# A change to a kernel

A Trainium2 kernel in raw Bass. Each change is traced through the code before it is run; then its result is given, and at the end why.

## The inputs

From the reference program:

~~~python
kernel_name = 'mk_adj_preln_d1_adj_r2_38cd06'
_drawn_inputs = setup_inputs
def setup_inputs(seed: int=0):
    np.random.seed(seed)
    _w = jnp.asarray
    def _rec_inputs():
        import jax
        import jax.numpy as jnp
        _gk = jax.random.key(seed)
        x = 7.22e-05 + 1 * jax.random.normal(jax.random.fold_in(_gk, 1), (128, 128, 512), jnp.float32)
        _a = jax.random.bernoulli(jax.random.fold_in(_gk, 2), 0.03125, (128, 128, 128))
        _a = jnp.logical_or(_a, jnp.swapaxes(_a, -1, -2))
        _a = jnp.logical_or(_a, jnp.eye(128, dtype=bool))
        _af = _a.astype(jnp.float32)
        _af = _af * jax.random.uniform(jax.random.fold_in(_gk, 3), (128, 128, 128), jnp.float32, 0.05, 4.42607)
        adj = _af
        return (x, adj)
    x, adj = _rec_inputs()
    def _L0_gnn_setup():
        import jax, jax.numpy as jnp
        import numpy as np
        NUM_HEADS = 16
        key = jax.random.key(seed)
        ks = jax.random.split(key, 7)
        B, N, D = (16, 256, 512)
        return {'x': jax.random.normal(ks[0], (B, N, D), dtype=jnp.float32), 'spatial_encoding': jax.random.normal(ks[1], (B, N, N), dtype=jnp.float32), 'edge_encoding': jax.random.normal(ks[2], (B, N, N), dtype=jnp.float32), 'Wq': jax.random.normal(ks[3], (D, D), dtype=jnp.float32) * D ** (-0.5), 'Wk': jax.random.normal(ks[4], (D, D), dtype=jnp.float32) * D ** (-0.5), 'Wv': jax.random.normal(ks[5], (D, D), dtype=jnp.float32) * D ** (-0.5), 'Wo': jax.random.normal(ks[6], (D, D), dtype=jnp.float32) * D ** (-0.5)}
    _L0_gnn_all = _L0_gnn_setup()
    _L0_gnn_in = {k: v for k, v in _L0_gnn_all.items() if k in ('Wq', 'Wk', 'Wv', 'Wo')}
    del _L0_gnn_all
    return {'x': x, 'adj': adj, 'L0_gnn_Wq': _L0_gnn_in['Wq'], 'L0_gnn_Wk': _L0_gnn_in['Wk'], 'L0_gnn_Wv': _L0_gnn_in['Wv'], 'L0_gnn_Wo': _L0_gnn_in['Wo']}
def setup_inputs(seed=0):
    import zlib
    import numpy as np
    out = dict(_drawn_inputs(seed))
    spreads = {}
    factors = {'L0_gnn_Wq': 2.917, 'L0_gnn_Wk': 2.876}
    for name, (base, spread) in spreads.items():
        noise = np.random.default_rng([zlib.crc32(name.encode()), seed]).standard_normal(out[name].shape)
        drawn = base * np.exp(spread * noise) if base else spread * noise
        out[name] = jnp.asarray(drawn.astype(out[name].dtype))
    for name, factor in factors.items():
        out[name] = (out[name] * factor).astype(out[name].dtype)
    return out
~~~

## The kernel

This version passes the check below. Lines that stand in the diff are not repeated here, as marked.

~~~python
from contextlib import ExitStack
import concourse.bass as bass
from concourse import mybir
ALU = mybir.AluOpType
ACT = mybir.ActivationFunctionType
AX = mybir.AxisListType
F32 = mybir.dt.float32
F32R = mybir.dt.float32r
P = 128
HEADS = 16
BODY = 4
# ... lines 12 to 28 stand in the diff
    @property
    def pair_parity(self):
# ... lines 31 to 37 stand in the diff
    HD = D // HEADS
    KC = D // P
    R = P // HD
# ... lines 41 to 46 stand in the diff
        return ctx.enter_context(nc.sbuf_tensor(name, shape, dt))
    def sem(name):
        return ctx.enter_context(nc.semaphore(name))
    x_of = x.rearrange("(g s) n d -> g s n d", s=BODY)
    adj_of = adj.rearrange("(g s) n m -> g s n m", s=BODY)
    out_of = out.rearrange("(g s) n d -> g s n d", s=BODY)
    with ctx:
        W_NAMES = ("q", "k", "v", "o")
        w_hi = [sb(f"w_hi_{n}", [P, KC, D], F32R) for n in W_NAMES]
        w_lo = [sb(f"w_lo_{n}", [P, KC, D], F32R) for n in W_NAMES]
        xs = sb("xs", [P, 2, BODY, D])
        adjs = sb("adjs", [P, BODY, N])
        adj2 = sb("adj2", [P, 2, N])
        stats = sb("stats", [P, 2, 6])
        moments = sb("moments", [P, 2, 2])
        rstd = sb("rstd", [P, 2, 2])
        hn = sb("hn", [P, 2, D])
        h_hi = [sb(f"h_hi{i}", [P, KC, PAIR], F32R) for i in range(2)]
# ... lines 65 to 90 stand in the diff
        x_in = [sem(f"x_in{i}") for i in range(BODY)]
        adj_in = [sem(f"adj_in{i}") for i in range(BODY)]
        out_done = [sem(f"out_done{i}") for i in range(2)]
        ident_set = sem("ident_set")
        const_set = sem("const_set")
# ... lines 96 to 108 stand in the diff
        stats_done = sem("stats_done")
        moments_done = sem("moments_done")
        h_normed = sem("h_normed")
        biased = sem("biased")
        max_done = sem("max_done")
# ... lines 114 to 128 stand in the diff
                    weight(0)
                    weight(1)
# ... lines 131 to 185 stand in the diff
        def _(pe):
            def product3(dst, hi_l, lo_l, hi_r, lo_r, chunks=range(KC)):
                for k in chunks:
                    pe.matmul(dst, hi_l(k), hi_r(k), start=(k == 0), stop=False)
                    pe.matmul(dst, hi_l(k), lo_r(k), start=False, stop=False)
                    last = pe.matmul(dst, lo_l(k), hi_r(k), start=False, stop=(k == KC - 1))
                return last
# ... lines 193 to 201 stand in the diff
                        rows = slice(HD * r, HD * r + HD)
                        last = pe.matmul(quad[r][:, c, :], qk[rows, b.pair_parity, c, 0, tok],
                                         qk[rows, b.pair_parity, c, 1, tok], start=True, stop=True)
                if KC - 1 in chunks:
                    last.then_inc(scores_ready, 1)
            def qk_chunk(b, half, bank):
                c = 2 * b.parity + half
                hi, lo = h_hi[b.pair_parity], h_lo[b.pair_parity]
                cols = slice(P * c, P * c + P)
                for i in range(2):
                    last = product3(bank[:, i * PAIR:(i + 1) * PAIR],
# ... lines 213 to 295 stand in the diff
            def exponentials(b, groups):
# ... lines 297 to 341 stand in the diff
            def low_weight(i):
                dve.wait_ge(w_high, i + 1)
                nc.vector.tensor_tensor(w_lo[i][:].rearrange("p c n -> p (c n)"), stage[i],
                                        w_hi[i][:].rearrange("p c n -> p (c n)").bitcast(F32),
                                        ALU.subtract).then_inc(w_low, 1)
            def reciprocals(b, part):
                cols = slice(part * HEADS // 2, (part + 1) * HEADS // 2)
                dve.wait_ge(exps, b.count(4, 2 * part + 2))
                nc.vector.reciprocal(inv[:, cols], sums[:, b.parity, cols]).then_inc(inv_done, 1)
            def live_rows_only(b, part):
                cols = slice(part * HEADS // 2, (part + 1) * HEADS // 2)
                if part == 0:
                    dve.wait_ge(abs_done, b.count(1, 1))
                dve.wait_ge(inv_done, b.count(2, part + 1))
# ... lines 356 to 438 stand in the diff
            pool.wait_ge(ident_set, 1)
            nc.gpsimd.affine_select(out=ident[:], in_=ident[:], compare_op=ALU.not_equal, fill=1.0, base=0,
                                    pattern=[[-1, P]], channel_multiplier=1).then_inc(ident_set, 1)
            nc.gpsimd.memset(consts[:, 0:1], EPS).then_inc(const_set, 1)
# ... lines 443 to 449 stand in the diff
                                        ALU.add).then_inc(adj_doubled, 1)
            def normalise(b, groups):
                for r in groups:
# ... lines 453 to 467 stand in the diff
                    nc.gpsimd.tensor_tensor(rstd[:, b.parity, 0:1], moments[:, b.parity, 1:2], consts[:, 0:1],
                                            ALU.add).then_inc(var_eps, 1)
# ... lines 470 to 475 stand in the diff
            steps(pool, step)
_INS = ["x", "adj", "L0_gnn_Wq", "L0_gnn_Wk", "L0_gnn_Wv", "L0_gnn_Wo"]
def kernel(**inputs):
    import numpy as np
    import concourse.bacc as bacc
    from concourse.bass_utils import run_bass_kernel_spmd
    nc = bacc.Bacc("TRN2", target_bir_lowering=False, num_devices=1)
    arrays, args = {}, []
    for name in _INS:
        a = np.asarray(inputs[name])
        a = np.ascontiguousarray(a.T if a.ndim == 2 else a)
        arrays[f"in_{name}"] = a
        args.append(nc.dram_tensor(f"in_{name}", a.shape, mybir.dt.from_np(a.dtype), kind="ExternalInput").ap())
    shape = inputs["x"].shape
    args.append(nc.dram_tensor("out_0", shape, F32, kind="ExternalOutput").ap())
    preln_graph_attention(nc, *args)
    r = run_bass_kernel_spmd(nc, [arrays], core_ids=[0])
    return r.results[0]["out_0"]
~~~

## The check

Each version is built for the chip and then run in the instruction-level simulator with its race detector on. The run must end, and the outputs must be finite and agree with the reference within bounds. A version can fail by a data race, a semaphore race, a deadlock, NaN or inf, wrong values, a read of memory that it has not written, or a refusal by the build. The simulator fills memory that was never written with NaN and refuses most reads of bytes that still belong to an earlier tile. The race detector takes semaphore waits and drains, with what follows from them, as order. Queue order serves between TensorE's matmuls and transposes, except in the row-tile case below; on another engine it does not order a compute instruction's write after an earlier compute instruction's read, whatever the distance. It also counts as data races, when nothing orders them, two engines on one PSUM bank and 32-partition quadrant, reads included; two matmuls from different row tiles of one tiling mode into one bank and quadrant; and two Pool instructions in which different Q7 cores both read or both write the same 16 partitions, the cores being counted from each operand's start partition. A wait on an engine's compute instruction covers its earlier compute instructions. Most reads of SBUF or PSUM bytes last written under another tensor's name are refused, padding included.

## Change 1, to the kernel above

~~~diff
--- before.py
+++ after.py
@@ -12,17 +12,18 @@
 LEAD = 5
 EPS = 1e-5
 class Batch:
-    def __init__(self, group, place):
-        self.group = group + place // BODY
-        self.place = place % BODY
+    def __init__(self, base, offset):
+        self.base, self.offset = base, offset
+        self.ahead, self.place = divmod(offset, BODY)
+        self.group = base + self.ahead
     def __add__(self, k):
-        return Batch(self.group, self.place + k)
+        return Batch(self.base, self.offset + k)
     def __sub__(self, k):
-        return Batch(self.group, self.place - k)
+        return Batch(self.base, self.offset - k)
     def count(self, per_batch, more=0):
-        return self.group * (BODY * per_batch) + (self.place * per_batch + more)
+        return self.base * (BODY * per_batch) + (self.offset * per_batch + more)
     def within(self, n):
-        return not isinstance(self.group, int) or 0 <= BODY * self.group + self.place < n
+        return not isinstance(self.base, int) or 0 <= BODY * self.base + self.offset < n
     @property
     def parity(self):
         return self.place % 2
@@ -31,7 +32,10 @@
         return self.place // 2
     @property
     def of_pair(self):
-        return Batch(self.group, self.place - self.place % 2)
+        return self - self.parity
+    @property
+    def of_group(self):
+        return self - self.place
 def preln_graph_attention(nc, x, adj, wqT, wkT, wvT, woT, out):
     B, N, D = x.shape
     assert N == P and D % P == 0 and B % BODY == 0
@@ -41,6 +45,9 @@
     assert HEADS == R * KC
     SCALE = float(D) ** -0.5
     PAIR = 2 * N
+    BLK = 32
+    Q = N // BLK
+    MOVES = [(i, j) for i in range(Q) for j in range(Q)]
     FIRST, LAST = 1, B // BODY - 2
     ctx = ExitStack()
     def sb(name, shape, dt=F32):
@@ -65,26 +72,28 @@
         h_lo = [sb(f"h_lo{i}", [P, KC, PAIR], F32R) for i in range(2)]
         qk = sb("qk", [P, 2, KC, 2, PAIR])
         vs = sb("vs", [P, BODY, D])
-        a = sb("a", [P, 2, HEADS, N])
-        pr = sb("pr", [P, 2, HEADS, N])
+        a = sb("a", [P, HEADS, N])
+        pr = sb("pr", [P, HEADS, N])
+        blocks = sb("blocks", [P, Q, HEADS, BLK])
+        prT = sb("prT", [P, Q, HEADS, BLK])
         negmax = sb("negmax", [P, 2, HEADS])
         absmax = sb("absmax", [P, 2, HEADS])
         sums = sb("sums", [P, 2, HEADS])
         inv = sb("inv", [P, HEADS])
         inv_live = sb("inv_live", [P, 2, HEADS])
-        prT = sb("prT", [P, R, KC, N])
         o_hi = sb("o_hi", [P, KC, N], F32R)
         o_lo = sb("o_lo", [P, KC, N], F32R)
         y = sb("y", [P, 2, D])
         ident = sb("ident", [P, P])
         consts = sb("consts", [P, 2])
-        stage = [pr[:, 0].rearrange("p h n -> p (h n)"), pr[:, 1].rearrange("p h n -> p (h n)"),
-                 a[:, 1].rearrange("p h n -> p (h n)"), prT[:].rearrange("p r c n -> p (r c n)")]
+        stage = [pr[:].rearrange("p h n -> p (h n)"), a[:].rearrange("p h n -> p (h n)"),
+                 blocks[:].rearrange("p j h n -> p (j h n)"), prT[:].rearrange("p i h n -> p (i h n)")]
         quad = [ctx.enter_context(nc.psum_tensor(f"quad{r}", [P, KC, N], F32)) for r in range(R)]
         bank_a = ctx.enter_context(nc.psum_tensor("bank_a", [P, D], F32))
         bank_b = ctx.enter_context(nc.psum_tensor("bank_b", [P, D], F32))
+        bank_c = ctx.enter_context(nc.psum_tensor("bank_c", [P, D], F32))
         bank_o = ctx.enter_context(nc.psum_tensor("bank_o", [P, KC, N], F32))
-        bank_t = ctx.enter_context(nc.psum_tensor("bank_t", [P, KC, N], F32))
+        bank_t = bank_a[:].rearrange("p (c n) -> p c n", c=KC)
         w_in = [sem(f"w_in{i}") for i in range(4)]
         w_high = sem("w_high")
         w_low = sem("w_low")
@@ -96,13 +105,11 @@
         scores_ready = sem("scores_ready")
         qk_ready = sem("qk_ready")
         v_ready = sem("v_ready")
-        prT_ready = sem("prT_ready")
         oT_ready = sem("oT_ready")
         rows_ready = sem("rows_ready")
         hT_ready = sem("hT_ready")
         qk_saved = sem("qk_saved")
         v_saved = sem("v_saved")
-        prT_saved_act = sem("prT_saved_act")
         oT_high = sem("oT_high")
         hT_high = sem("hT_high")
         exps = sem("exps")
@@ -114,15 +121,18 @@
         abs_done = sem("abs_done")
         inv_done = sem("inv_done")
         inv_live_done = sem("inv_live_done")
-        prT_saved_dve = sem("prT_saved_dve")
+        blocks_turned = sem("blocks_turned")
         oT_low = sem("oT_low")
         hT_low = sem("hT_low")
         y_done = sem("y_done")
+        blocks_moved = sem("blocks_moved")
         adj_doubled = sem("adj_doubled")
         var_eps = sem("var_eps")
         rstd_done = sem("rstd_done")
         normed = sem("normed")
         block = ctx.enter_context(nc.Block())
+        def x_ring(b, halves):
+            return xs[:, halves[b.ahead % 2], b.place, :]
         def steps(eng, step, weight=None):
             for n in range(-LEAD, BODY * FIRST):
                 if weight and n == 2 - LEAD:
@@ -131,55 +141,58 @@
                     weight(2)
                 if weight and n == -1:
                     weight(3)
-                step(Batch(0, n))
+                step(Batch(0, n), (0, 1))
             with eng.Fori(FIRST, LAST, 1) as g:
+                halves = (eng.snap(g % 2), eng.snap(1 - g % 2)) if step.__name__ == "step_x" else None
                 for s in range(BODY):
-                    step(Batch(g, s))
-            for n in range(BODY * LAST, B):
-                step(Batch(0, n))
+                    step(Batch(g, s), halves)
+            for n in range(BODY * LAST, B + 1):
+                step(Batch(0, n), (0, 1))
         @block.sync
         def _(sp):
             def load_weight(i, src):
                 sp.dma_start(stage[i].rearrange("p (c n) -> p c n", c=KC),
                              src.rearrange("(c p) n -> p c n", p=P)).then_inc(w_in[i], 16)
-            def load_x(b, ring_half):
-                sp.dma_start(xs[:, ring_half, b.place, :], x_of[b.group, b.place]).then_inc(x_in[b.place], 16)
+            def load_x(b, halves=(0, 1)):
+                sp.dma_start(x_ring(b, halves), x_of[b.group, b.place]).then_inc(x_in[b.place], 16)
             def load_adj(b):
                 sp.dma_start(adjs[:, b.place, :], adj_of[b.group, b.place]).then_inc(adj_in[b.place], 16)
-            load_x(Batch(0, 0), 0)
-            load_x(Batch(0, 1), 0)
+            load_x(Batch(0, 0))
+            load_x(Batch(0, 1))
             load_weight(0, wqT)
             load_weight(1, wkT)
-            load_x(Batch(0, 2), 0)
-            load_x(Batch(0, 3), 0)
+            load_x(Batch(0, 2))
+            load_x(Batch(0, 3))
             load_weight(2, wvT)
             for n in range(BODY):
                 load_adj(Batch(0, n))
             load_weight(3, woT)
             for n in range(BODY, 2 * BODY):
                 sp.wait_ge(stats_done, n - BODY + 1)
-                load_x(Batch(0, n), 1)
+                load_x(Batch(0, n))
             for n in range(BODY, BODY + 2):
                 sp.wait_ge(adj_doubled, n - BODY + 1)
                 load_adj(Batch(0, n))
-            def step(t, g, here):
-                sp.wait_ge(y_done, t.count(1, 1))
-                sp.dma_start(out_of[t.group, t.place], y[:, t.parity, :]).then_inc(out_done[t.parity], 16)
-                b = t + 2 * BODY
-                if b.within(B):
-                    load_x(b, here)
+            def step_x(t, halves):
+                if t.within(B):
+                    sp.wait_ge(blocks_turned, t.count(2, 2))
+                    if (t - 1).within(B):
+                        sp.wait_ge(oT_ready, t.count(1))
+                    for i, j in MOVES:
+                        sp.dma_start(prT[BLK * j:BLK * j + BLK, i, :, :],
+                                     blocks[BLK * i:BLK * i + BLK, j, :, :]).then_inc(blocks_moved, 16)
+                u = t - 1
+                if u.within(B):
+                    sp.wait_ge(y_done, u.count(1, 1))
+                    sp.dma_start(out_of[u.group, u.place], y[:, u.parity, :]).then_inc(out_done[u.parity], 16)
+                    b = u + 2 * BODY
+                    if b.within(B):
+                        load_x(b, halves)
                 b = t + (BODY + 2)
-                if b.within(B):
+                if t.within(B) and b.within(B):
                     sp.wait_ge(adj_doubled, (b - BODY).count(1, 1))
                     load_adj(b)
-            for n in range(BODY * FIRST):
-                step(Batch(0, n), None, (n // BODY) % 2)
-            with sp.Fori(FIRST, LAST, 1) as g:
-                half = sp.snap(g % 2)
-                for s in range(BODY):
-                    step(Batch(g, s), g, half)
-            for n in range(BODY * LAST, B):
-                step(Batch(0, n), None, (n // BODY) % 2)
+            steps(sp, step_x)
             sp.wait_ge(out_done[0], 16 * (B // 2))
             sp.wait_ge(out_done[1], 16 * (B // 2))
         @block.tensor
@@ -193,9 +206,8 @@
             def scores(b, chunks):
                 if 0 in chunks:
                     pe.wait_ge(qk_saved, b.of_pair.count(2, 4))
-                if 0 in chunks and (b - 2).within(B):
-                    pe.wait_ge(prT_saved_act, (b - 2).count(2, 2))
-                    pe.wait_ge(prT_saved_dve, (b - 2).count(2, 2))
+                if 0 in chunks and (b - 1).within(B):
+                    pe.wait_ge(biased, b.count(4))
                 tok = slice(b.parity * N, b.parity * N + N)
                 for c in chunks:
                     for r in range(R):
@@ -213,83 +225,63 @@
                                     lambda k: w_hi[i][:, k, cols], lambda k: w_lo[i][:, k, cols],
                                     lambda k: hi[:, k, :], lambda k: lo[:, k, :])
                 last.then_inc(qk_ready, 1)
-            def value_rows(b, chunks):
-                hi, lo = h_hi[b.pair_parity], h_lo[b.pair_parity]
-                tok = slice(b.parity * N, b.parity * N + N)
-                last = product3(bank_a[:], lambda k: hi[:, k, tok], lambda k: lo[:, k, tok],
-                                lambda k: w_hi[2][:, k, :], lambda k: w_lo[2][:, k, :], chunks)
-                if KC - 1 in chunks:
-                    last.then_inc(v_ready, 1)
-            def step(t):
+            def step(t, _):
                 b = t + 1
                 if b.within(B):
                     scores(b, range(KC // 2))
-                b = t + 3
-                if b.within(B):
-                    pe.wait_ge(hT_low, b.of_pair.count(1, 2))
-                    if not (b - 1).within(B):
-                        pe.wait_ge(w_high, 2)
-                        pe.wait_ge(w_low, 2)
-                    if (b - 1).within(B):
-                        pe.wait_ge(v_saved, b.count(1))
-                    qk_chunk(b, 0, bank_a)
+                u = t - 1
+                if u.within(B):
+                    if not (u - 1).within(B):
+                        pe.wait_ge(w_high, 4)
+                        pe.wait_ge(w_low, 4)
+                    pe.wait_ge(oT_low, u.count(1, 1))
+                    if (t + 2).within(B):
+                        pe.wait_ge(v_saved, t.count(1, 3))
+                    elif (u - 1).within(B):
+                        pe.wait_ge(y_done, u.count(1))
+                    product3(bank_c[:], lambda k: o_hi[:, k, :], lambda k: o_lo[:, k, :],
+                             lambda k: w_hi[3][:, k, :], lambda k: w_lo[3][:, k, :]).then_inc(rows_ready, 1)
                 b = t + 1
                 if b.within(B):
                     scores(b, range(KC // 2, KC))
-                b = t + 3
-                if b.within(B):
-                    if (t - 1).within(B):
-                        pe.wait_ge(y_done, t.count(1))
-                    elif (b - 1).within(B):
-                        pe.wait_ge(qk_saved, b.count(2))
-                    qk_chunk(b, 1, bank_b)
-                if t.within(B):
-                    for r in range(R):
-                        pe.wait_ge(biased, (t + 1).count(4, r + 1) if (t + 1).within(B) else t.count(4, 4))
-                        pe.wait_ge(normed, t.count(4, r + 1))
-                        for c in range(KC):
-                            last = pe.transpose(quad[r][:, c, :], pr[:, t.parity, KC * r + c, :], ident[:])
-                        last.then_inc(prT_ready, 1)
                 b = t + 3
                 if b.within(B):
                     if not (b - 1).within(B):
                         pe.wait_ge(w_high, 3)
                         pe.wait_ge(w_low, 3)
-                    pe.wait_ge(qk_saved, b.count(2, 1))
-                    value_rows(b, range(KC // 2))
-                if t.within(B):
-                    pe.wait_ge(prT_saved_act, t.count(2, 2))
-                    pe.wait_ge(prT_saved_dve, t.count(2, 2))
+                    pe.wait_ge(hT_low, t.count(1, LEAD) if (t + LEAD - 1).within(B) else b.of_pair.count(1, 2))
+                    qk_chunk(b, 0, bank_a)
+                    if (b - 1).within(B):
+                        pe.wait_ge(qk_saved, b.count(2))
+                    qk_chunk(b, 1, bank_b)
+                    if u.within(B):
+                        pe.wait_ge(y_done, u.count(1, 1))
+                    elif (b - 1).within(B):
+                        pe.wait_ge(v_saved, b.count(1))
+                    hi, lo = h_hi[b.pair_parity], h_lo[b.pair_parity]
+                    tok = slice(b.parity * N, b.parity * N + N)
+                    product3(bank_c[:], lambda k: hi[:, k, tok], lambda k: lo[:, k, tok],
+                             lambda k: w_hi[2][:, k, :], lambda k: w_lo[2][:, k, :]).then_inc(v_ready, 1)
+                b = t + LEAD
+                if b.within(B):
+                    if not (b - 1).within(B):
+                        pe.wait_ge(ident_set, 2)
+                    pe.wait_ge(h_normed, b.count(1, 1))
+                    if (t + 3).within(B):
+                        pe.wait_ge(qk_saved, (t + 3).count(2, 1))
+                    elif (b - 1).within(B):
+                        pe.wait_ge(hT_low, b.count(1))
+                    for k in range(KC):
+                        last = pe.transpose(bank_t[:, k, :], hn[:, b.parity, P * k:P * k + P], ident[:])
+                    last.then_inc(hT_ready, 1)
+                if t.within(B):
+                    pe.wait_ge(blocks_moved, t.count(16 * len(MOVES), 16 * len(MOVES)))
                     for c in range(KC):
                         for r in range(R):
                             f = P * c + HD * r
                             last = pe.matmul(bank_o[HD * r:HD * r + HD, c, :], vs[:, t.place, f:f + HD],
-                                             prT[:, r, c, :], start=True, stop=True)
+                                             prT[:, :, KC * r + c, :], start=True, stop=True)
                     last.then_inc(oT_ready, 1)
-                b = t + 3
-                if b.within(B):
-                    value_rows(b, range(KC // 2, KC))
-                b = t + LEAD
-                if b.within(B):
-                    if not (b - 1).within(B):
-                        pe.wait_ge(ident_set, 2)
-                    pe.wait_ge(h_normed, b.count(1, 1))
-                    if (b - 1).within(B):
-                        pe.wait_ge(hT_low, b.count(1))
-                    for k in range(KC):
-                        last = pe.transpose(bank_t[:, k, :], hn[:, b.parity, P * k:P * k + P], ident[:])
-                    last.then_inc(hT_ready, 1)
-                if t.within(B):
-                    if not (t - 1).within(B):
-                        pe.wait_ge(w_high, 4)
-                        pe.wait_ge(w_low, 4)
-                    pe.wait_ge(oT_low, t.count(1, 1))
-                    if (t + 3).within(B):
-                        pe.wait_ge(qk_saved, (t + 3).count(2, 2))
-                    elif (t - 1).within(B):
-                        pe.wait_ge(y_done, t.count(1))
-                    product3(bank_b[:], lambda k: o_hi[:, k, :], lambda k: o_lo[:, k, :],
-                             lambda k: w_hi[3][:, k, :], lambda k: w_lo[3][:, k, :]).then_inc(rows_ready, 1)
             steps(pe, step)
         @block.scalar
         def _(act):
@@ -297,45 +289,53 @@
                 for r in groups:
                     if r == 0 and not (b - 1).within(B):
                         act.wait_ge(w_low, len(W_NAMES))
-                    if r == 0:
-                        act.wait_ge(max_done, b.count(1, 1))
+                    if r == 0 and (b - 1).within(B):
+                        act.wait_ge(blocks_turned, b.count(2))
+                    if r % 2 == 0:
+                        act.wait_ge(max_done, b.count(2, r // 2 + 1))
                     for c in range(KC):
                         i = KC * r + c
-                        last = nc.scalar.activation(pr[:, b.parity, i, :], a[:, b.parity, i, :], ACT.Exp,
+                        last = nc.scalar.activation(pr[:, i, :], a[:, i, :], ACT.Exp,
                                                     bias=negmax[:, b.parity, i:i + 1], scale=1.0,
                                                     accum_out=sums[:, b.parity, i:i + 1])
                     last.then_inc(exps, 1)
+            def save_qk(b, half, bank):
+                c = 2 * b.parity + half
+                act.wait_ge(qk_ready, b.count(2, half + 1))
+                nc.scalar.copy(qk[:, b.pair_parity, c, :, :].rearrange("p i n -> p (i n)"),
+                               bank[:]).then_inc(qk_saved, 1)
             def high_weight(i):
                 act.wait_ge(w_in[i], 16)
                 nc.scalar.copy(w_hi[i][:].rearrange("p c n -> p (c n)"), stage[i]).then_inc(w_high, 1)
-            def step(t):
-                if t.within(B):
-                    exponentials(t, (2, 3))
-                b = t + 3
-                if b.within(B):
-                    for half, bank in enumerate((bank_a, bank_b)):
-                        c = 2 * b.parity + half
-                        act.wait_ge(qk_ready, b.count(2, half + 1))
-                        nc.scalar.copy(qk[:, b.pair_parity, c, :, :].rearrange("p i n -> p (i n)"),
-                                       bank[:]).then_inc(qk_saved, 1)
-                if t.within(B):
-                    for r in (0, 2):
-                        act.wait_ge(prT_ready, t.count(4, r + 1))
-                        nc.scalar.copy(prT[:, r, :, :], quad[r][:]).then_inc(prT_saved_act, 1)
-                    act.wait_ge(oT_ready, t.count(1, 1))
-                    nc.scalar.copy(o_hi[:], bank_o[:]).then_inc(oT_high, 1)
-                b = t + 3
-                if b.within(B):
-                    act.wait_ge(v_ready, b.count(1, 1))
-                    nc.scalar.copy(vs[:, b.place, :], bank_a[:]).then_inc(v_saved, 1)
-                b = t + LEAD
+            def step(t, _):
+                b = t + (LEAD - 1)
                 if b.within(B):
                     act.wait_ge(hT_ready, b.count(1, 1))
                     tok = slice(b.parity * N, b.parity * N + N)
-                    nc.scalar.activation(h_hi[b.pair_parity][:, :, tok], bank_t[:], ACT.Relu).then_inc(hT_high, 1)
+                    nc.scalar.activation(h_hi[b.pair_parity][:, :, tok], bank_t, ACT.Relu).then_inc(hT_high, 1)
+                u = t - 1
+                if u.within(B):
+                    act.wait_ge(oT_ready, u.count(1, 1))
+                    nc.scalar.copy(o_hi[:], bank_o[:]).then_inc(oT_high, 1)
                 b = t + 1
                 if b.within(B):
                     exponentials(b, (0, 1))
+                b = t + 3
+                if b.within(B):
+                    save_qk(b, 0, bank_a)
+                b = t + 1
+                if b.within(B):
+                    exponentials(b, (2,))
+                b = t + 3
+                if b.within(B):
+                    save_qk(b, 1, bank_b)
+                b = t + 1
+                if b.within(B):
+                    exponentials(b, (3,))
+                b = t + 3
+                if b.within(B):
+                    act.wait_ge(v_ready, b.count(1, 1))
+                    nc.scalar.copy(vs[:, b.place, :], bank_c[:]).then_inc(v_saved, 1)
             steps(act, step, high_weight)
         @block.vector
         def _(dve):
@@ -356,83 +356,78 @@
                 nc.vector.scalar_tensor_tensor(out=inv_live[:, b.parity, cols], in0=absmax[:, b.parity, cols],
                                                scalar=0.0, in1=inv[:, cols], op0=ALU.not_equal,
                                                op1=ALU.mult).then_inc(inv_live_done, 1)
-            def step(t, s, half):
-                def ring(b, k):
-                    return xs[:, b.group % 2 if half is None else half[(s + k) // BODY % 2], b.place, :]
+            def turn_blocks(b, part):
+                heads = slice(part * HEADS // 2, (part + 1) * HEADS // 2)
+                dve.wait_ge(normed, b.count(4, 2 * part + 2))
+                if part == 0 and (b - 1).within(B):
+                    dve.wait_ge(blocks_moved, b.count(16 * len(MOVES)))
+                nc.vector.transpose(blocks[:, :, heads, :].rearrange("p j h q -> p h j q"),
+                                    pr[:, heads, :].rearrange("p h (j m) -> p h j m", j=Q)).then_inc(blocks_turned, 1)
+            def bias(b, groups):
+                for r in groups:
+                    nc.vector.scalar_tensor_tensor(
+                        out=a[:, KC * r:KC * r + KC, :], in0=quad[r][:], scalar=SCALE,
+                        in1=adj2[:, b.parity:b.parity + 1, :].to_broadcast([P, KC, N]),
+                        op0=ALU.mult, op1=ALU.add).then_inc(biased, 1)
+            def row_max(b, part):
+                heads = slice(part * HEADS // 2, (part + 1) * HEADS // 2)
+                dve.wait_ge(biased, b.count(4, 2 * part + 2))
+                nc.vector.tensor_reduce(negmax[:, b.parity, heads], a[:, heads, :], AX.X, ALU.max,
+                                        negate=True).then_inc(max_done, 1)
+            def step_x(t, halves):
                 b = t + LEAD
                 if b.within(B):
-                    dve.wait_ge(x_in[b.place], (b - b.place).count(4, 16))
+                    dve.wait_ge(x_in[b.place], b.of_group.count(4, 16))
                 if t.within(B):
                     reciprocals(t, 1)
                 if b.within(B):
-                    nc.vector.bn_stats(stats[:, b.parity, :], ring(b, LEAD)).then_inc(stats_done, 1)
+                    nc.vector.bn_stats(stats[:, b.parity, :], x_ring(b, halves)).then_inc(stats_done, 1)
                     dve.wait_ge(stats_done, b.count(1, 1))
                 if t.within(B):
                     live_rows_only(t, 1)
                 if b.within(B):
                     nc.vector.bn_aggr(moments[:, b.parity, :], stats[:, b.parity, :]).then_inc(moments_done, 1)
-                b = t + 1
-                if b.within(B):
-                    dve.wait_ge(scores_ready, b.count(1, 1))
-                    dve.wait_ge(adj_doubled, b.count(1, 1))
-                    if (b - 2).within(B):
-                        dve.wait_ge(exps, (b - 2).count(4, 4))
-                    for r in range(R):
-                        nc.vector.scalar_tensor_tensor(
-                            out=a[:, b.parity, KC * r:KC * r + KC, :], in0=quad[r][:], scalar=SCALE,
-                            in1=adj2[:, b.parity:b.parity + 1, :].to_broadcast([P, KC, N]),
-                            op0=ALU.mult, op1=ALU.add).then_inc(biased, 1)
-                if t.within(B):
-                    for r in (1, 3):
-                        dve.wait_ge(prT_ready, t.count(4, r + 1))
-                        nc.vector.tensor_copy(prT[:, r, :, :], quad[r][:]).then_inc(prT_saved_dve, 1)
-                b = t + 1
-                if b.within(B):
-                    dve.wait_ge(biased, b.count(4, 4))
-                    nc.vector.tensor_reduce(negmax[:, b.parity, :], a[:, b.parity, :, :], AX.X, ALU.max,
-                                            negate=True).then_inc(max_done, 1)
+                u = t - 1
+                if u.within(B):
+                    dve.wait_ge(oT_high, u.count(1, 1))
+                    nc.vector.tensor_tensor(o_lo[:], bank_o[:], o_hi[:].bitcast(F32), ALU.subtract).then_inc(oT_low, 1)
+                b = t + (LEAD - 1)
+                if b.within(B):
+                    dve.wait_ge(hT_high, b.count(1, 1))
+                    tok = slice(b.parity * N, b.parity * N + N)
+                    nc.vector.scalar_tensor_tensor(out=h_lo[b.pair_parity][:, :, tok], in0=bank_t, scalar=0.0,
+                                                   in1=h_hi[b.pair_parity][:, :, tok].bitcast(F32),
+                                                   op0=ALU.max, op1=ALU.subtract).then_inc(hT_low, 1)
+                if t.within(B):
+                    turn_blocks(t, 1)
+                if u.within(B):
+                    dve.wait_ge(rows_ready, u.count(1, 1))
+                    if (u - 2).within(B):
+                        dve.wait_ge(out_done[u.parity], (u - 2 - u.parity).count(8, 16))
+                    nc.vector.tensor_tensor(y[:, u.parity, :], bank_c[:], x_ring(u, halves), ALU.add).then_inc(y_done, 1)
                 b = t + LEAD
                 if b.within(B):
                     dve.wait_ge(rstd_done, b.count(1, 1))
                     if (b - 2).within(B):
                         dve.wait_ge(hT_ready, (b - 2).count(1, 1))
-                    nc.vector.tensor_scalar(hn[:, b.parity, :], ring(b, LEAD), moments[:, b.parity, 0:1],
+                    nc.vector.tensor_scalar(hn[:, b.parity, :], x_ring(b, halves), moments[:, b.parity, 0:1],
                                             rstd[:, b.parity, 1:2], ALU.subtract, ALU.mult).then_inc(h_normed, 1)
-                if t.within(B):
-                    dve.wait_ge(oT_high, t.count(1, 1))
-                    nc.vector.tensor_tensor(o_lo[:], bank_o[:], o_hi[:].bitcast(F32), ALU.subtract).then_inc(oT_low, 1)
-                b = t + LEAD
-                if b.within(B):
-                    dve.wait_ge(hT_high, b.count(1, 1))
-                    tok = slice(b.parity * N, b.parity * N + N)
-                    nc.vector.scalar_tensor_tensor(out=h_lo[b.pair_parity][:, :, tok], in0=bank_t[:], scalar=0.0,
-                                                   in1=h_hi[b.pair_parity][:, :, tok].bitcast(F32),
-                                                   op0=ALU.max, op1=ALU.subtract).then_inc(hT_low, 1)
-                b = t + 1
-                if b.within(B):
-                    nc.vector.tensor_reduce(absmax[:, b.parity, :], a[:, b.parity, :, :], AX.X, ALU.max,
+                b = t + 1
+                if b.within(B):
+                    dve.wait_ge(scores_ready, b.count(1, 1))
+                    dve.wait_ge(adj_doubled, b.count(1, 1))
+                    if (b - 1).within(B):
+                        dve.wait_ge(exps, b.count(4))
+                    bias(b, (0, 1))
+                    row_max(b, 0)
+                    bias(b, (2, 3))
+                    row_max(b, 1)
+                    nc.vector.tensor_reduce(absmax[:, b.parity, :], a[:], AX.X, ALU.max,
                                             apply_absolute_value=True).then_inc(abs_done, 1)
                     reciprocals(b, 0)
                     live_rows_only(b, 0)
-                if t.within(B):
-                    dve.wait_ge(rows_ready, t.count(1, 1))
-                    if (t - 2).within(B):
-                        dve.wait_ge(out_done[t.parity], (t - 2 - t.parity).count(8, 16))
-                    nc.vector.tensor_tensor(y[:, t.parity, :], bank_b[:], ring(t, 0), ALU.add).then_inc(y_done, 1)
-            for n in range(-LEAD, BODY * FIRST):
-                if n == 2 - LEAD:
-                    low_weight(0)
-                    low_weight(1)
-                    low_weight(2)
-                if n == -1:
-                    low_weight(3)
-                step(Batch(0, n), n % BODY, None)
-            with dve.Fori(FIRST, LAST, 1) as g:
-                half = (dve.snap(g % 2), dve.snap(1 - g % 2))
-                for s in range(BODY):
-                    step(Batch(g, s), s, half)
-            for n in range(BODY * LAST, B):
-                step(Batch(0, n), n % BODY, None)
+                    turn_blocks(b, 0)
+            steps(dve, step_x, low_weight)
         @block.gpsimd
         def _(pool):
             nc.gpsimd.memset(ident[:], 0.0).then_inc(ident_set, 1)
@@ -443,7 +438,7 @@
             nc.gpsimd.memset(consts[:, 1:2], -0.5).then_inc(const_set, 1)
             pool.wait_ge(const_set, 2)
             def double_adj(b):
-                pool.wait_ge(adj_in[b.place], (b - b.place).count(4, 16))
+                pool.wait_ge(adj_in[b.place], b.of_group.count(4, 16))
                 if (b - 2).within(B):
                     pool.wait_ge(biased, (b - 2).count(4, 4))
                 nc.gpsimd.tensor_tensor(adj2[:, b.parity, :], adjs[:, b.place, :], adjs[:, b.place, :],
@@ -453,15 +448,12 @@
                     if r % 2 == 0:
                         pool.wait_ge(inv_live_done, b.count(2, r // 2 + 1))
                     heads = slice(KC * r, KC * r + KC)
-                    nc.gpsimd.tensor_tensor(pr[:, b.parity, heads, :], pr[:, b.parity, heads, :],
+                    nc.gpsimd.tensor_tensor(pr[:, heads, :], pr[:, heads, :],
                                             inv_live[:, b.parity, heads].unsqueeze(2).to_broadcast([P, KC, N]),
                                             ALU.mult).then_inc(normed, 1)
-            def step(t):
+            def step(t, _):
                 if t.within(B):
                     normalise(t, (2, 3))
-                b = t + 2
-                if b.within(B):
-                    double_adj(b)
                 b = t + LEAD
                 if b.within(B):
                     pool.wait_ge(moments_done, b.count(1, 1))
@@ -470,6 +462,9 @@
                     pool.wait_ge(var_eps, b.count(1, 1))
                     nc.gpsimd.tensor_tensor(rstd[:, b.parity, 1:2], rstd[:, b.parity, 0:1], consts[:, 1:2],
                                             ALU.pow).then_inc(rstd_done, 1)
+                b = t + 2
+                if b.within(B):
+                    double_adj(b)
                 b = t + 1
                 if b.within(B):
                     normalise(b, (0, 1))
~~~

### Trace

1. Hunks in order.
   - `Batch` now keeps `base, offset` and derives `ahead, place, group`; `of_group` is new.
   - `BLK=32`, `Q=4` and `MOVES` (16 pairs) appear.
   - `a` and `pr` lose their parity slot; `blocks` is added; `prT` becomes `[P,Q,HEADS,BLK]`; `stage` is remapped; `bank_c` is added; `bank_t` becomes a view of `bank_a`.
   - The prT semaphores go; `blocks_turned` and `blocks_moved` come.
   - `steps` hands out `halves` and runs to `B + 1`.
   - SP issues 16 block moves per batch and stores the output one step later.
   - PE loses the pr transposes and delays the output product to u=t-1. It uses `bank_c` for values and rows, and PV reads the new prT.
   - ACT is reordered. DVE gets `turn_blocks`, a split `bias`/`row_max`, and y at u. Pool moves `double_adj` later.

2. Index arithmetic. In the loop, g=1, s=0 and u=t-1 give offset -1, so divmod yields ahead -1, place 3, group 0: batch 3. Its ring half is `halves[-1 % 2]` = `1 - g%2` = 0, and batch 3 was loaded in half 0. `b = u + 8` is batch 11 with ahead 1, the same half as u. `out_done` for u=3 is offset -1-2-1=-4, so 32-32+16 = 16, one store of that parity. The prologue ends with u=2 loading x 10, the loop begins with 11, and the epilogue's t=120 loads 127. Step t=128 has only u=127. The indices close.

3. Is the block transpose the right one? The input view `p h (j m)` is transposed in 32×32 blocks, so `blocks[32i+m, j, h, q] = pr[32i+q, h, 32j+m]`. The move `prT[BLK*j.., i] <- blocks[BLK*i.., j]` gives `prT[32j+m, i, h, q] = pr[32i+q, h, 32j+m]`. The matmul streams (i,q), which is query order, against `vs[key, f:f+HD]`, and head `KC*r + c` pairs with `f = P*c + HD*r` as in the scores. The values are right. The Trainium skill says VectorE transposes exactly such 32×32 blocks, SBUF to SBUF. Input and output both have three free dims, [8,4,32]. The moving operand's free size is 4×32=128, as is the output's; that it has one more dim is a builder matter that no line settles.

4. Space. The halves dropped from `a` and `pr` save 8 KiB each per partition, and `blocks` adds 8 KiB, so SBUF shrinks. PSUM holds four quads plus a, b, c, o: eight banks of 2 KiB. Each stage view has 2048 elements, equal to KC*D.

5. Do the stage buffers get overwritten early? `pr` is first written by exponentials(0), after `act.wait_ge(w_low, len(W_NAMES))`. `a` and `blocks` are written by DVE after `scores_ready` of batch 0, which follows PE's wait for `w_low` 3 and so covers DVE's own earlier reads. `prT` is written by DMAs after `blocks_turned` 2, later on DVE than low_weight(3), which itself waited for `w_high` 4. Closed.

6. `bank_a` now has two users; can a chunk overwrite hT still being read? PE step t, chunk 0 of t+3: `t.count(1, LEAD)` = t+5 means hT_low through t+4. ACT's relu precedes that, since DVE waits for `hT_high`. Transposes of t+5 then wait `(t + 3).count(2, 1)`, the save of chunk 0. At t=-4 only `hT_low` 1 is needed, and DVE step -4 gives it. From t=124 the wait is of_pair 126, so 128: every hT_low. Closed on both sides.

7. `bank_c`. rows(u) at t waits `t.count(1, 3)`, so v_saved through t+2; value_rows(t+3) then waits `y_done` of u. At t=126 the branch becomes y_done(124). At t=125 it is v_saved 128, the last value, issued at t=124. No engine pair is left unordered.

8. `bank_o` and `o_hi`. PV(t) comes after PE's `oT_low` wait for t-1, which follows both reads of bank_o. ACT rewrites o_hi(u) after `oT_ready` of u, later on PE than rows(u-1). o_lo follows `oT_high`. Ordered.

9. Single `pr`. exp(b) waits `blocks_turned` at 2b, both turns of b-1, which themselves follow the normalisation. turn part 0 waits normed 4b+2 and part 1 waits 4b+4. Single `a`: bias(b) waits exps 4b for ACT's reads. DVE's own absmax read of b-1 was waited for by `abs_done` in live_rows_only part 0, which covers the row_max reads as well. Does absmax see all of `a`? row_max part 1 has just waited for biased 4b+4. Closed.

10. `inv` has one copy. reciprocals(b+1,0) waits for exps of b+1, which follow max_done(b+1), later on DVE than live_rows_only(b,0). Part 1 is alike, since live_rows_only(b,1) also precedes row_max(b+1). inv_live of b-2 was read by Pool before DVE's later `normed` waits.

11. `blocks` and `prT` through DMA. Could DVE rewrite blocks during the moves? turn part 0 of b waits `blocks_moved` at 256b, all 16 DMAs of b-1 in full; part 1 is later still. Could a move overwrite prT during PV? SP waits `oT_ready` at t, that is PV(t-1). Is the shared semaphore a race? The skill's DMA page warns that two DMAs sharing one semaphore can fill each other's count. Here every wait is for the full 256 per batch, and moves of b+1 start only after turns that waited for those of b. No partial count is ever waited on. PV waits 256(t+1), ending at 32768; the Trainium skill gives no ceiling for a semaphore, so this remains a small unknown.

12. `vs` and h. PV(0) needs v_saved(0): the value_rows branch at t=0 waits v_saved 3. Value t+3 rewrites the place of t-1 after PV(t-1) on PE, through v_ready. Relu(t+4) rewrites the pair slot of t or t+1 after hT_ready, following qk and values of t+1 on PE. qk's slot follows the scores of two pairs before, through qk_ready.

13. DVE small buffers. bn_aggr(t+5) overwrites moments of t+3: its hn read precedes hT_ready(t+3), and DVE waited for hT_high(t+3) in step t-1. rstd on Pool follows moments_done. y and the x reload: the load waits y_done(u), which covers the earlier stats and hn reads. x_in of u+4 was already consumed at step u-1, so increments do not mix.

14. Deadlock around one step. PE: scores(t+1), rows(t-1), qk, values, hT(t+5), PV(t). ACT starts with relu(t+4) and o_hi(t-1), both fed by PE step t-1. DVE's o_lo and h_lo follow those; turn(t,1) needs Pool's first action of step t. y needs rows, which need only oT_low. bias(t+1) needs scores_ready, issued before any PE wait for y. exps then allow save_qk 0, which allows hT(t+5); hn(t+5) is already done. The last DVE turn(t+1,0) needs moves of t, which SP issues before its wait for y_done(t-1), and needs Pool's last action. Pool's double_adj(t+2) needs only biased(t) and an adj loaded four steps earlier. No cycle. At start, weights 0 to 2 precede step -3 and weight 3 precedes step -1; SP queues w3 before its first stats wait.

15. Weighing. No printed line yields a race, a stall or a wrong index. The riskiest new access is the reuse of `bank_a` for hT, closed by `pe.wait_ge(hT_low, t.count(1, LEAD) ...)` and the `qk_saved` wait. What remains is builder acceptance of the four-dimensional transpose and moving operand, and the count 32768. The forecast is a pass.

Verdict before the run: it passes the check (chance of passing: 77 in 100).

### Result

The version passed the check.

## Why change 1 passed

A near version failed with a data race:

~~~text
RaceCondition: Serialization hazard (Pool instruction with Q7 core 2 reading SBUF partitions 32-47 then Pool instruction with Q7 core 0 reading SBUF partitions 32-47): the earlier instruction is Pool instruction #28 and engine Pool is only synchronized with Pool instructions through #26 when the current instruction issues; two Q7 cores both reading, or both writing, the same 16 SBUF partitions at the same time can corrupt data and hang the Pool engine (seen on trn2 hardware). Make the Pool engine wait for the earlier instruction's completion before it issues the current one.
Earlier instruction:
[cut]
~~~

From that version to this one:

~~~diff
--- before.py
+++ after.py
@@ -48,5 +48,5 @@
     BLK = 32
     Q = N // BLK
-    MOVES = [(i, j) for i in range(Q) for j in range(Q) if i != j]
+    MOVES = [(i, j) for i in range(Q) for j in range(Q)]
     FIRST, LAST = 1, B // BODY - 2
     ctx = ExitStack()
@@ -127,5 +127,4 @@
         y_done = sem("y_done")
         blocks_moved = sem("blocks_moved")
-        diagonal_copied = sem("diagonal_copied")
         adj_doubled = sem("adj_doubled")
         var_eps = sem("var_eps")
@@ -278,5 +277,4 @@
                 if t.within(B):
                     pe.wait_ge(blocks_moved, t.count(16 * len(MOVES), 16 * len(MOVES)))
-                    pe.wait_ge(diagonal_copied, t.count(Q, Q))
                     for c in range(KC):
                         for r in range(R):
@@ -364,5 +362,4 @@
                 if part == 0 and (b - 1).within(B):
                     dve.wait_ge(blocks_moved, b.count(16 * len(MOVES)))
-                    dve.wait_ge(diagonal_copied, b.count(Q))
                 nc.vector.transpose(blocks[:, :, heads, :].rearrange("p j h q -> p h j q"),
                                     pr[:, heads, :].rearrange("p h (j m) -> p h j m", j=Q)).then_inc(blocks_turned, 1)
@@ -466,15 +463,7 @@
                     nc.gpsimd.tensor_tensor(rstd[:, b.parity, 1:2], rstd[:, b.parity, 0:1], consts[:, 1:2],
                                             ALU.pow).then_inc(rstd_done, 1)
-                if t.within(B):
-                    pool.wait_ge(blocks_turned, t.count(2, 2))
-                    if (t - 1).within(B):
-                        pool.wait_ge(oT_ready, t.count(1))
                 b = t + 2
                 if b.within(B):
                     double_adj(b)
-                if t.within(B):
-                    for i in range(Q):
-                        rows = slice(BLK * i, BLK * i + BLK)
-                        nc.gpsimd.tensor_copy(prT[rows, i, :, :], blocks[rows, i, :, :]).then_inc(diagonal_copied, 1)
                 b = t + 1
                 if b.within(B):
~~~

The easiest place to break was the diagonal blocks, i == j, which must also reach `prT`. The near version's `MOVES` skipped them and Pool copied them with `nc.gpsimd.tensor_copy(prT[rows, i, :, :], blocks[rows, i, :, :])`.

For i = 1 that operand starts at partition 32, so core 0 reads 32-47. An instruction over all 128 partitions starts at 0, so its core 2 reads 32-47. The message names exactly these cores and partitions and says Pool was synchronized only through #26 while the earlier read was #28.

The earlier instruction is cut. It is likely `double_adj`, issued just before the copies: nothing on Pool waits for its completion before the copies, and the preceding `var_eps` wait covers only the add before the `pow`.

This version moves all 16 pairs with `MOVES = [(i, j) for i in range(Q) for j in range(Q)]` as DMAs from SP. The Pool compute operands printed here then all start at partition 0, so core k always has the same 16 partitions. PE's `blocks_moved` wait now covers the diagonal too.

The deciding rule is the checker's, in its message: two Q7 cores reading the same 16 partitions without a completion wait between them. The GPSIMD skill page agrees that consecutive Pool instructions are no barrier between cores. The pass settles nothing about the chip.

The trace in hindsight. Steps 3 and 11 carry the transfer: the moved blocks give the right layout, and PV waits for all 256 increments per batch. No step asked which partitions Pool's cores serve, the risk that the near version shows; steps 3 and 11 are sound but miss that one.

Step 14 is false in "issued before any PE wait for y": at t = 126, `pe.wait_ge(y_done, u.count(1))` waits for 125 and stands before the second half of scores(127). It makes no cycle, since y of batch 124 comes from DVE step 125. Its clause that rows need only `oT_low` is false too: up to t = 125 they also wait `pe.wait_ge(v_saved, t.count(1, 3))`, whose last increment comes from ACT step t-1, so this makes no cycle either.

The pass settles two doubts for this checker: builder acceptance of the transpose and the moving operand (steps 3 and 15), and the final count of 32768 (step 11).

To carry over. When work moves to or from Pool on a 32-partition slice, count the Q7 cores from each operand's start partition. Look for a completion wait against every neighbouring Pool instruction that starts elsewhere.
